# Rework of the start-up: bias loaded once and spread by matmul, halved weight loads, first casts and remainders moved later

A Trainium2 kernel in raw Bass, reviewed for correctness before it was run.

## The reference

~~~python
import numpy as np
import jax
import jax.numpy as jnp
def _softmax(x, axis=-1):
    return jax.nn.softmax(x, axis=axis)
def _gelu(x):
    return jax.nn.gelu(x, approximate=True)
def _silu(x):
    return jax.nn.silu(x)
def _sigmoid(x):
    return jax.nn.sigmoid(x)
def _layernorm(x, axis=-1, eps=1e-05):
    m = jnp.mean(x, axis=axis, keepdims=True)
    v = jnp.var(x, axis=axis, keepdims=True)
    return (x - m) / jnp.sqrt(v + eps)
def _scatter_add(tgt, idx, src, axis=0):
    return tgt.at[idx].add(src)
def _segment_sum(src, seg, n):
    return jax.ops.segment_sum(src, seg, n)
kernel_name = 'mk_cond_resid_d1_seqx_r2_45fdf4'
def setup_inputs(seed: int=0):
    np.random.seed(seed)
    _w = jnp.asarray
    def _rec_inputs():
        import jax
        import jax.numpy as jnp
        _rk = jax.random.key(seed)
        x = -0.000125 + 0.9999 * jax.random.normal(jax.random.fold_in(_rk, 1), (32, 512, 512), jnp.float32)
        _lenS = 512 - jax.random.randint(jax.random.fold_in(_rk, 7), (32,), 0, max(1, 512 // 4) + 1, jnp.int32)
        _lenS2 = 512 - jax.random.randint(jax.random.fold_in(_rk, 8), (32,), 0, max(1, 512 // 4) + 1, jnp.int32)
        cond_1024 = -0.00493535 + 1.00056 * jax.random.normal(jax.random.fold_in(_rk, 11), (32, 512), jnp.float32)
        return (x, cond_1024)
    x, cond_1024 = _rec_inputs()
    def _L0_cond_setup():
        import jax, jax.numpy as jnp
        import numpy as np
        import math
        N, T, D, H = (64, 256, 512, 512)
        key = jax.random.key(seed)
        k1, k2, k3, k4 = jax.random.split(key, 4)
        x = jax.random.normal(k1, (N, T, D), dtype=jnp.float32)
        h0 = jax.random.normal(k2, (N, H), dtype=jnp.float32)
        Wx = jax.random.normal(k3, (D, 4 * H), dtype=jnp.float32) / math.sqrt(D)
        Wh = jax.random.normal(k4, (H, 4 * H), dtype=jnp.float32) / math.sqrt(H)
        b = jnp.zeros((4 * H,), dtype=jnp.float32)
        return {'x': x, 'h0': h0, 'Wx': Wx, 'Wh': Wh, 'b': b}
    _L0_cond_all = _L0_cond_setup()
    _L0_cond_in = {k: v for k, v in _L0_cond_all.items() if k in ('Wx', 'Wh', 'b')}
    del _L0_cond_all
    return {'x': x, 'cond_1024': cond_1024, 'L0_cond_Wx': _L0_cond_in['Wx'], 'L0_cond_Wh': _L0_cond_in['Wh'], 'L0_cond_b': _L0_cond_in['b']}
def reference(x, cond_1024, L0_cond_Wx, L0_cond_Wh, L0_cond_b):
    import jax
    import jax.numpy as jnp
    def _L0_cond_ref(x, h0, Wx, Wh, b):
        import jax, jax.numpy as jnp
        import numpy as np
        import math
        N, T, D, H = (64, 256, 512, 512)
        Hdim = h0.shape[1]
        c0 = jnp.zeros_like(h0)
        xW = jnp.einsum('ntd,dk->tnk', x, Wx) + b
        def step(carry, xw_t):
            prev_h, prev_c = carry
            a = xw_t + prev_h @ Wh
            i = jax.nn.sigmoid(a[:, :Hdim])
            f = jax.nn.sigmoid(a[:, Hdim:2 * Hdim])
            o = jax.nn.sigmoid(a[:, 2 * Hdim:3 * Hdim])
            g = jnp.tanh(a[:, 3 * Hdim:])
            next_c = f * prev_c + i * g
            next_h = o * jnp.tanh(next_c)
            return ((next_h, next_c), next_h)
        _, hs = jax.lax.scan(step, (h0, c0), xW)
        return jnp.transpose(hs, (1, 0, 2))
    x = x + _L0_cond_ref(x, cond_1024, L0_cond_Wx, L0_cond_Wh, L0_cond_b)
    return x
_drawn_inputs = setup_inputs
def setup_inputs(seed=0):
    import zlib
    import numpy as np
    out = dict(_drawn_inputs(seed))
    spreads = {'L0_cond_b': (0.0, 0.1)}
    factors = {}
    for name, (base, spread) in spreads.items():
        noise = np.random.default_rng([zlib.crc32(name.encode()), seed]).standard_normal(out[name].shape)
        drawn = base * np.exp(spread * noise) if base else spread * noise
        out[name] = jnp.asarray(drawn.astype(out[name].dtype))
    for name, factor in factors.items():
        out[name] = (out[name] * factor).astype(out[name].dtype)
    return out
~~~

## The kernel before

This version passed the check below.

~~~python
from contextlib import ExitStack
import concourse.bass as bass
from concourse import mybir
ALU = mybir.AluOpType
ACT = mybir.ActivationFunctionType
F32 = mybir.dt.float32
F16 = mybir.dt.float16
P = 128
GATES = 4
WSCALE = 64.0
CHUNK = 8
GROUP = 4
SLOTS = 4
BODY = 4
PLAIN = 16
PAIR0, GROUP0 = PLAIN // 2, PLAIN // GROUP
P_A11, P_S1, P_S2, P_A12, P_S3, P_S4, P_A22 = range(7)
W_B11, W_B12, W_B21, W_B22 = P_A11, 7, P_A12, P_S4
EARLY, LATE = slice(0, 3), slice(3, 7)
W_PLACE = {W_B11: (0, 0), W_B12: (0, 1), W_B21: (2, 0), W_B22: (2, 1),
           P_S3: (2, 1), P_S1: (0, 1), P_S2: (0, 0), P_A22: (2, 0)}
FORMED = tuple((n, k) for n in (P_S3, P_S1, P_S2, P_A22) for k in range(2))
FORM_AT = (0, 1, 2, 2, 3, 4, 5, 6)
CAST_AT = (3, 4, 5, 6, 7, 8, 9, 10)
REST_AT = (6, 7, 8, 9, 10, 11, 12, 14)
BIAS_AT = 13
A11, S1, S2, A21, A12, S3, S4, A22 = range(8)
F_EARLY, F_LATE = slice(0, 3), slice(4, 8)
def lstm_residual(nc, x, h0, w_x, w_h, bias, out):
    N, T, D = x.shape
    H = h0.shape[1]
    J = D // P
    assert D == H and J * N == P and w_x.shape[1] == GATES * H
    G = GATES * P
    HALF = G // 2
    B = P // 2
    RING = CHUNK * SLOTS
    CHUNKS = T // CHUNK
    assert T % CHUNK == 0 and CHUNK == 2 * GROUP and CHUNKS > SLOTS and GROUP == 4 and BODY == 4
    X_DMA = 16 * J
    UNSCALE = 1.0 / WSCALE
    x_v = [x[:, :, j * P:(j + 1) * P] for j in range(J)]
    out_v = [out[:, :, j * P:(j + 1) * P] for j in range(J)]
    w_v = [w.rearrange("(p k) c -> k p c", k=J)[k] for w in (w_x, w_h) for k in range(J)]
    with ExitStack() as ctx:
        def sb(name, shape, dt):
            return ctx.enter_context(nc.sbuf_tensor(name, shape, dt))
        def psum(name, shape, dt):
            return ctx.enter_context(nc.psum_tensor(name, shape, dt))
        def sem(name):
            return ctx.enter_context(nc.semaphore(name))
        xw_hi = sb("xw_hi", [P, 8, 2, J, HALF], F16)
        xw_lo = sb("xw_lo", [P, 8, 2, J, HALF], F16)
        hw_hi = sb("hw_hi", [P, J, J, G], F16)
        hw_lo = sb("hw_lo", [P, J, J, G], F16)
        w_raw = sb("w_raw", [P, 2 * J, GATES * H], F32)
        bias_raw = sb("bias_raw", [P, G], F32)
        bias_diff = sb("bias_diff", [P, HALF], F32)
        zeros = sb("zeros", [P, G], F16)
        x_ring = sb("x_ring", [P, RING * P], F32)
        h0_raw = sb("h0_raw", [P, P], F32)
        x_now = sb("x_now", [P, GROUP * P], F32)
        x_blocks = sb("x_blocks", [P, 2, 2, 8, B], F32)
        xT_hi = sb("xT_hi", [P, 2, 7, B], F16)
        xT_lo = sb("xT_lo", [P, 2, 7, B], F16)
        xp_hi = sb("xp_hi", [P, GROUP, J, N], F16)
        xp_lo = sb("xp_lo", [P, GROUP, J, N], F16)
        s1t1 = sb("s1t1", [P, HALF], F32)
        h_hi = sb("h_hi", [P, P], F16)
        h_lo = sb("h_lo", [P, P], F16)
        h_full = sb("h_full", [P, GROUP, P], F32)
        hT_hi = sb("hT_hi", [P, P], F16)
        hT_lo = sb("hT_lo", [P, P], F16)
        i_f = sb("i_f", [P, 2 * P], F32)
        g_gate = sb("g_gate", [P, P], F32)
        o_gate = sb("o_gate", [P, P], F32)
        c_state = sb("c_state", [P, P], F32)
        i_g = sb("i_g", [P, P], F32)
        f_c = sb("f_c", [P, P], F32)
        tanh_c = sb("tanh_c", [P, P], F32)
        if_even = [psum(f"if_even{p}", [P, G], F32) for p in range(2)]
        if_odd = [psum(f"if_odd{p}", [P, G], F32) for p in range(2)]
        og_even = psum("og_even", [P, G], F32)
        og_odd = psum("og_odd", [P, G], F32)
        s1t1_sum = psum("s1t1_sum", [P, G], F32)
        plain_even = psum("plain_even", [P, G], F32)
        plain_odd = if_even[1]
        w_loaded = [sem(f"w_loaded{n}") for n in range(2 * J)]
        w_half_loaded = sem("w_half_loaded")
        bias_loaded = sem("bias_loaded")
        h0_loaded = sem("h0_loaded")
        x_first_loaded = sem("x_first_loaded")
        x_loaded = sem("x_loaded")
        out_stored = sem("out_stored")
        w_diff_ready = sem("w_diff_ready")
        xw_hi_ready = [sem(f"xw_hi_ready{n}") for n in range(8)]
        xw_lo_ready = [sem(f"xw_lo_ready{n}") for n in range(8)]
        hw_hi_ready = sem("hw_hi_ready")
        hw_lo_ready = sem("hw_lo_ready")
        bias_diff_ready = sem("bias_diff_ready")
        zeros_ready = sem("zeros_ready")
        banks_open = sem("banks_open")
        c_zeroed = sem("c_zeroed")
        x_now_ready = sem("x_now_ready")
        x_blocks_ready = sem("x_blocks_ready")
        xp_hi_ready = sem("xp_hi_ready")
        xp_ready = sem("xp_ready")
        plain_seeded = sem("plain_seeded")
        early_hi_ready = sem("early_hi_ready")
        early_ready = sem("early_ready")
        late_hi_ready = sem("late_hi_ready")
        late_ready = sem("late_ready")
        a11_done = sem("a11_done")
        s1_done = sem("s1_done")
        s2_done = sem("s2_done")
        s3_done = sem("s3_done")
        a22_done = sem("a22_done")
        seeded = sem("seeded")
        if_even_ready = sem("if_even_ready")
        s1t1_ready = sem("s1t1_ready")
        og_even_ready = sem("og_even_ready")
        og_odd_ready = sem("og_odd_ready")
        plain_gates_ready = sem("plain_gates_ready")
        if_gates_ready = sem("if_gates_ready")
        og_gates_ready = sem("og_gates_ready")
        if_ready = sem("if_ready")
        g_ready = sem("g_ready")
        o_ready = sem("o_ready")
        i_g_ready = sem("i_g_ready")
        c_ready = sem("c_ready")
        tanh_c_ready = sem("tanh_c_ready")
        h_hi_ready = sem("h_hi_ready")
        h_full_ready = sem("h_full_ready")
        h_lo_ready = sem("h_lo_ready")
        hT_hi_ready = sem("hT_hi_ready")
        hT_lo_ready = sem("hT_lo_ready")
        out_ready = sem("out_ready")
        block = ctx.enter_context(nc.Block())
        def steps(engine, step, body=CHUNK, begin=0):
            with nc.Fori(begin, T // body - 1, engines=(engine,), hint_back_edge=True) as c:
                for s in range(body):
                    step(c * body + s, s, body, c)
            for s in range(body):
                step(T - body + s, s, body - 1 - s, T // body - 1)
        def blocks_count(group, n):
            if isinstance(group, int) and group < GROUP0:
                return group * 2 + min(n, 2)
            return group * 6 + (n - 4 * GROUP0)
        def ring_of(group):
            return bass.ds(group % (RING // GROUP) * (GROUP * P), GROUP * P)
        def in_ring(j, slot, first=0, count=CHUNK):
            rows = x_ring[j * N:(j + 1) * N, bass.ds(slot * (CHUNK * P) + first * P, count * P)]
            return rows.rearrange("n (t f) -> n t f", f=P)
        def load_first(engine, j):
            engine.dma_start(in_ring(j, 0, 0, GROUP), x_v[j][:, 0:GROUP, :]).then_inc(x_first_loaded, 16)
        def load_bias(engine, j):
            src = bias.rearrange("(o g f) -> o g f", o=1, g=GATES)[:, :, j * P:(j + 1) * P]
            engine.dma_start(bias_raw[j * N:(j + 1) * N, :].rearrange("p (g f) -> p g f", g=GATES),
                             src.broadcast_to([N, GATES, P])).then_inc(bias_loaded, 16)
        @block.sync
        def _(sp):
            def load_x(slot, t0):
                for j in range(J):
                    sp.dma_start(in_ring(j, slot), x_v[j][:, bass.ds(t0, CHUNK), :]).then_inc(x_loaded, 16)
            def store(slot, t0, first=0, count=CHUNK):
                for j in range(J):
                    sp.dma_start(out_v[j][:, bass.ds(t0 + first, count), :],
                                 in_ring(j, slot, first, count)).then_inc(out_stored, 16)
            def chunk(c, loads=True):
                slot, t_out, t_in = c % SLOTS, c * CHUNK, (c + SLOTS) * CHUNK
                if not isinstance(c, int):
                    slot, t_out, t_in = sp.snap(slot), sp.snap(t_out), sp.snap(t_in)
                sp.wait_ge(out_ready, c * CHUNK + CHUNK)
                store(slot, t_out)
                if loads:
                    sp.wait_ge(x_loaded, (c + SLOTS) * X_DMA)
                    sp.wait_ge(out_stored, c * X_DMA + X_DMA)
                    load_x(slot, t_in)
            for j in range(J // 2):
                load_first(sp, j)
            for j in range(J // 2):
                load_bias(sp, j)
            for gates in range(2):
                cols = slice(gates * HALF * J, (gates + 1) * HALF * J)
                sp.dma_start(w_raw[:, 0, cols], w_v[0][:, cols]).then_inc((w_half_loaded, w_loaded[0])[gates], 16)
            for n in range(1, 2 * J):
                sp.dma_start(w_raw[:, n, :], w_v[n]).then_inc(w_loaded[n], 16)
            for j in range(J):
                sp.dma_start(in_ring(j, 0, GROUP, GROUP), x_v[j][:, GROUP:CHUNK, :]).then_inc(x_loaded, 16)
            for c in range(1, SLOTS):
                sp.wait_ge(x_loaded, c * X_DMA)
                load_x(c, c * CHUNK)
            with sp.Fori(0, CHUNKS - SLOTS) as c:
                chunk(c)
            for c in range(CHUNKS - SLOTS, CHUNKS - 1):
                chunk(c, loads=False)
            slot = (CHUNKS - 1) % SLOTS
            sp.wait_ge(out_ready, T - GROUP)
            store(slot, T - CHUNK, 0, GROUP)
            sp.wait_ge(out_ready, T - 1)
            store(slot, T - CHUNK, GROUP, GROUP - 1)
            sp.wait_ge(out_ready, T)
            sp.dma_start(out[:, T - 1, :].rearrange("n (j f) -> j n f", j=J),
                         x_ring[:, ((slot + 1) * CHUNK - 1) * P:(slot + 1) * CHUNK * P]).then_inc(out_stored, 16)
            sp.wait_ge(out_stored, (CHUNKS + 1) * X_DMA + 16)
        @block.tensor
        def _(pe):
            def product(bank, n, pair, first=0, last=6, start=False):
                for g in range(first, last):
                    part, k = divmod(g, 2)
                    x_part, w_part = ((xT_hi, xw_hi), (xT_hi, xw_lo), (xT_lo, xw_hi))[part]
                    for j in range(J):
                        mm = nc.tensor.matmul(bank[j * N:(j + 1) * N, 0:HALF], x_part[:, pair, n, k * N:(k + 1) * N],
                                              w_part[:, n, k, j, :], start=start and g == 0, stop=False,
                                              skip_group_check=True)
                return mm
            def recur_add(bank, half, hT, w, k):
                for j in range(J):
                    mm = nc.tensor.matmul(bank[j * N:(j + 1) * N, 0:HALF], hT[:, k * N:(k + 1) * N],
                                          w[:, k, j, half * HALF:(half + 1) * HALF],
                                          start=False, stop=False, skip_group_check=True)
                return mm
            def plain_bank(s):
                return plain_odd if s % 2 else plain_even
            def plain_add(bank, part, halves, w, slot, k):
                first, last = ((W_B11, W_B12), (W_B21, W_B22))[k // 2]
                blocks = slice(first, last + 1, last - first) if len(halves) == 2 else (first, last)[halves[0]]
                cols = slice(halves[0] * HALF, (halves[-1] + 1) * HALF)
                for j in range(J):
                    nc.tensor.matmul(bank[j * N:(j + 1) * N, cols], part[:, slot, k, :], w[:, blocks, k % 2, j, :],
                                     start=False, stop=False, skip_group_check=True)
            def banks_of(s):
                return (if_odd[s // 2 % 2], og_odd) if s % 2 else (if_even[s // 2 % 2], og_even)
            def plain(t):
                pe.wait_ge(plain_seeded, t + 1)
                pe.wait_ge(xp_ready, t + 1)
                for part, w in ((xp_hi, xw_hi), (xp_hi, xw_lo), (xp_lo, xw_hi)):
                    for k in range(J):
                        plain_add(plain_bank(t), part, (0, 1), w, t % GROUP, k)
            def plain_recur_add(bank, hT, w, k):
                for j in range(J):
                    mm = nc.tensor.matmul(bank[j * N:(j + 1) * N, :], hT[:, k * N:(k + 1) * N], w[:, k, j, :],
                                          start=False, stop=False, skip_group_check=True)
                return mm
            def plain_recur(t):
                pe.wait_ge(hT_hi_ready, t + 1)
                for w in (hw_hi, hw_lo):
                    for k in range(J):
                        plain_recur_add(plain_bank(t), hT_hi, w, k)
                pe.wait_ge(hT_lo_ready, t + 1)
                for k in range(J):
                    mm = plain_recur_add(plain_bank(t), hT_lo, hw_hi, k)
                mm.then_inc(plain_gates_ready, 1)
            def keep_going():
                for _ in range(3):
                    for j in range(J):
                        nc.tensor.matmul(s1t1_sum[j * N:(j + 1) * N, :], zeros[:, 0:N], zeros[:, :],
                                         start=True, stop=True)
            def first_step():
                bank = plain_even
                pe.wait_ge(plain_seeded, 1)
                pe.wait_ge(xp_ready, 1)
                for k in range(J):
                    for half in range(2):
                        n = ((W_B11, W_B12), (W_B21, W_B22))[k // 2][half]
                        pe.wait_ge(xw_hi_ready[n], k % 2 + 1)
                        plain_add(bank, xp_hi, (half,), xw_hi, 0, k)
                        plain_add(bank, xp_lo, (half,), xw_hi, 0, k)
                        pe.wait_ge(xw_lo_ready[n], k % 2 + 1)
                        plain_add(bank, xp_hi, (half,), xw_lo, 0, k)
                    keep_going()
                pe.wait_ge(hT_lo_ready, 1)
                for k in range(J):
                    pe.wait_ge(hw_hi_ready, (k + 1) * J)
                    plain_recur_add(bank, hT_hi, hw_hi, k)
                    plain_recur_add(bank, hT_lo, hw_hi, k)
                    if k == J - 1:
                        keep_going()
                    pe.wait_ge(hw_lo_ready, k + 1)
                    mm = plain_recur_add(bank, hT_hi, hw_lo, k)
                    if k < J - 1:
                        keep_going()
                mm.then_inc(plain_gates_ready, 1)
            def recur(t, s):
                now = t + 1 if isinstance(t, int) else pe.snap(t + 1)
                banks = banks_of(s)
                pe.wait_ge(hT_hi_ready, now)
                for half in range(2):
                    for w in (hw_hi, hw_lo):
                        for k in range(J):
                            recur_add(banks[half], half, hT_hi, w, k)
                    if not half:
                        pe.wait_ge(hT_lo_ready, now)
                    for k in range(J):
                        mm = recur_add(banks[half], half, hT_lo, hw_hi, k)
                    mm.then_inc((if_gates_ready, og_gates_ready)[half], 1)
            def open_pair(q, p):
                pe.wait_ge(seeded, q + (1 - PAIR0))
                pe.wait_ge(early_ready, q + (1 - PAIR0))
                product(if_odd[p], P_A11, p).then_inc(a11_done, 1)
            def middle(q, p):
                if isinstance(q, int) and q == PAIR0:
                    pe.wait_ge(xw_lo_ready[P_S1], 2)
                    pe.wait_ge(xw_lo_ready[P_S2], 2)
                else:
                    pe.wait_ge(s1t1_ready, q - PAIR0)
                product(s1t1_sum, P_S1, p, start=True).then_inc(s1_done, 1)
                pe.wait_ge(if_even_ready, q + (1 - PAIR0))
                product(if_odd[p], P_S2, p).then_inc(s2_done, 1)
                pe.wait_ge(late_ready, q + (1 - PAIR0))
                product(if_even[p], P_A12, p, last=3)
            def close_even(q, p):
                if isinstance(q, int) and q == PAIR0:
                    pe.wait_ge(xw_lo_ready[P_S3], 2)
                pe.wait_ge(og_even_ready, q + (1 - PAIR0))
                product(if_odd[p], P_S3, p).then_inc(s3_done, 1)
                product(if_even[p], P_A12, p, first=3)
                product(og_even, P_S4, p)
            def close_odd(q, p):
                pe.wait_ge(og_odd_ready, q + (1 - PAIR0))
                product(if_odd[p], P_A22, p).then_inc(a22_done, 1)
            def step(t, s, left, c, plain_steps=0):
                q, p = c * (BODY // 2) + s // 2, s // 2 % 2
                if plain_steps <= 0:
                    recur(t, s)
                elif t == 0:
                    first_step()
                else:
                    plain_recur(t)
                if plain_steps > 1:
                    plain(t + 1)
                if s % 2 == 0:
                    if left >= 3 and plain_steps <= 2:
                        middle(q + 1, 1 - p)
                    if plain_steps <= 0:
                        close_odd(q, p)
                else:
                    if left >= 2 and plain_steps <= 1:
                        close_even(q + 1, 1 - p)
                    if left >= 4 and plain_steps <= 3:
                        open_pair(q + 2, p)
            pe.wait_ge(zeros_ready, 1)
            for bank in (plain_even, *if_even, *if_odd, og_even, og_odd):
                mm = nc.tensor.matmul(bank[:, :], zeros[:, 0:P], zeros[:, :], start=True, stop=True)
            mm.then_inc(banks_open, 1)
            for t in range(PLAIN):
                step(t, t % BODY, BODY, t // BODY, PLAIN - t)
            pe.wait_ge(xw_lo_ready[P_A22], 2)
            steps(mybir.EngineType.PE, step, BODY, begin=PLAIN // BODY)
        @block.scalar
        def _(act):
            def seed(p):
                nc.scalar.activation(if_odd[p][:, 0:HALF], bias_raw[:, 0:HALF], ACT.Copy,
                                     scale=WSCALE).then_inc(seeded, 1)
            def seed_plain(t):
                nc.scalar.activation((plain_odd if t % 2 else plain_even)[:, :], bias_raw[:, :], ACT.Copy,
                                     scale=WSCALE).then_inc(plain_seeded, 1)
            def copy_even(q, p):
                act.wait_ge(a11_done, q + (1 - PAIR0))
                nc.scalar.activation(if_even[p][:, 0:HALF], if_odd[p][:, 0:HALF], ACT.Copy).then_inc(if_even_ready, 1)
            def copy_x(group):
                nc.scalar.activation(x_now[:, :], x_ring[:, ring_of(group)], ACT.Copy).then_inc(x_now_ready, 1)
            def cast_plain(t):
                act.wait_ge(x_blocks_ready, blocks_count(t // GROUP, 2))
                first = (A11, A21)[t % 2]
                nc.scalar.activation(xp_hi[:, t % GROUP, :, :].rearrange("p (h k) e -> p h (k e)", h=2),
                                     x_blocks[:, t // GROUP % 2, t // 2 % 2, first:first + 5:4, :],
                                     ACT.Copy).then_inc(xp_hi_ready, 1)
            def cast_early(group, pair):
                act.wait_ge(x_blocks_ready, blocks_count(group, 6))
                nc.scalar.activation(xT_hi[:, pair % 2, EARLY, :], x_blocks[:, pair // 2 % 2, pair % 2, F_EARLY, :],
                                     ACT.Copy).then_inc(early_hi_ready, 1)
            def cast_late(group, pair):
                act.wait_ge(x_blocks_ready, blocks_count(group, 6))
                nc.scalar.activation(xT_hi[:, pair % 2, LATE, :], x_blocks[:, pair // 2 % 2, pair % 2, F_LATE, :],
                                     ACT.Copy).then_inc(late_hi_ready, 1)
            def step(t, s, left, c):
                q, r = c * (CHUNK // 2) + s // 2, s // 2
                plain_steps = PLAIN - t if isinstance(t, int) else 0
                i_f_bank, og_bank = (if_odd[r % 2], og_odd) if s % 2 else (if_even[r % 2], og_even)
                if plain_steps > 0:
                    i_f_bank = plain_odd if s % 2 else plain_even
                    og_bank = i_f_bank[:, HALF:G]
                    act.wait_ge(plain_gates_ready, t + 1)
                else:
                    act.wait_ge(if_gates_ready, t + (1 - PLAIN))
                nc.scalar.activation(i_f[:, :], i_f_bank[:, 0:2 * P], ACT.Sigmoid,
                                     scale=UNSCALE).then_inc(if_ready, 1)
                if plain_steps <= 0:
                    act.wait_ge(og_gates_ready, t + (1 - PLAIN))
                nc.scalar.activation(g_gate[:, :], og_bank[:, P:2 * P], ACT.Tanh,
                                     scale=UNSCALE).then_inc(g_ready, 1)
                nc.scalar.activation(o_gate[:, :], og_bank[:, 0:P], ACT.Sigmoid,
                                     scale=UNSCALE).then_inc(o_ready, 1)
                if s % 2 and left >= 4 and plain_steps <= 3:
                    act.wait_ge(if_ready, t + 1)
                    seed(r % 2)
                act.wait_ge(c_ready, t + 1)
                nc.scalar.activation(tanh_c[:, :], c_state[:, :], ACT.Tanh).then_inc(tanh_c_ready, 1)
                if plain_steps > 2:
                    act.wait_ge(o_ready, t + 1)
                    seed_plain(t + 2)
                if plain_steps > GROUP:
                    cast_plain(t + GROUP)
                if s % 2:
                    if left >= 4 and plain_steps <= 3:
                        if plain_steps == 1:
                            act.wait_ge(o_ready, PLAIN)
                        copy_even(q + 2, r % 2)
                    if left >= 6 and plain_steps <= 5:
                        cast_early(c * 2 + (s + 5) // GROUP, r + 3)
                if s % GROUP == 0 and left >= CHUNK:
                    if s == 0:
                        act.wait_ge(x_loaded, (c + 2) * X_DMA)
                    act.wait_ge(x_blocks_ready, blocks_count(c * 2 + s // GROUP + 1, 6))
                    copy_x(c * 2 + s // GROUP + 2)
                if s % 2 == 0 and left >= 5 and plain_steps <= 4:
                    if plain_steps <= 0:
                        act.wait_ge(a22_done, q + (1 - PAIR0))
                    cast_late(c * 2 + (s + 4) // GROUP, r + 2)
                for piece, (n, k) in enumerate(FORMED):
                    if plain_steps > 0 and CAST_AT[piece] == t:
                        act.wait_ge(w_diff_ready, piece + 1)
                        split_x_hi(n, *W_PLACE[n], k)
            def split_hi(src, dst):
                return nc.scalar.activation(dst, src, ACT.Copy, scale=WSCALE)
            def split_x_hi(n, k0, gates, k):
                split_hi(w_raw[:, k0 + k, gates * HALF * J:(gates + 1) * HALF * J]
                         .rearrange("p (g j f) -> p g j f", g=2, j=J),
                         xw_hi[:, n, k, :, :].rearrange("p j (g f) -> p g j f", g=2)).then_inc(xw_hi_ready[n], 1)
            def split_h_hi(k):
                src = w_raw[:, J + k, :].rearrange("p (g j f) -> p j g f", g=GATES, j=J)
                dst = hw_hi[:, k, :, :].rearrange("p j (g f) -> p j g f", g=GATES)
                for j in range(J):
                    split_hi(src[:, j, :, :], dst[:, j, :, :]).then_inc(hw_hi_ready, 1)
            for j in range(J // 2, J):
                load_first(act, j)
            act.dma_start(h0_raw[:, :], h0.rearrange("n (j f) -> j n f", j=J)).then_inc(h0_loaded, 16)
            for j in range(J // 2, J):
                load_bias(act, j)
            act.preload_act_table_set("sigmoid_and_others")
            act.wait_ge(x_first_loaded, X_DMA)
            copy_x(0)
            for t in range(GROUP):
                cast_plain(t)
            act.wait_ge(bias_loaded, 16 * J)
            act.wait_ge(banks_open, 1)
            seed_plain(0)
            for k in range(J):
                for n in ((W_B11, W_B12), (W_B21, W_B22))[k // 2]:
                    act.wait_ge(w_half_loaded if n == W_B11 and k == 0 else w_loaded[k], 16)
                    split_x_hi(n, *W_PLACE[n], k % 2)
                if k == 2:
                    seed_plain(1)
            for k in range(J):
                act.wait_ge(w_loaded[J + k], 16)
                split_h_hi(k)
            act.wait_ge(x_loaded, X_DMA)
            act.wait_ge(x_blocks_ready, 2)
            copy_x(1)
            for t in range(PLAIN):
                step(t, t % CHUNK, CHUNK, t // CHUNK)
            steps(mybir.EngineType.Activation, step, begin=PLAIN // CHUNK)
        @block.vector
        def _(dve):
            def transpose_h(ready, part, to, done, count):
                dve.wait_ge(ready, count)
                nc.vector.transpose(to[:, :].rearrange("p (k e) -> p k e", k=J),
                                    part[:, :].rearrange("p (e k) -> p k e", k=J)).then_inc(done, 1)
            def transpose_x(group, g, odd):
                dve.wait_ge(x_now_ready, group + 1)
                src = x_now[:, :].rearrange("p (q s e k) -> p q s k e", q=2, s=2, k=J)
                first = (A11, A21)[odd]
                dst = x_blocks[:, g % 2, :, first:first + 5:4, :]
                nc.vector.transpose(dst, src[:, :, odd, :, :]).then_inc(x_blocks_ready, 1)
            def combine(group, g, to, a, b, op, after):
                blocks = x_blocks[:, g % 2, :, :, :]
                dve.wait_ge(x_blocks_ready, blocks_count(group, after))
                nc.vector.tensor_tensor(blocks[:, :, to, :], blocks[:, :, a, :], blocks[:, :, b, :],
                                        op).then_inc(x_blocks_ready, 1)
            def combine_first(group, g):
                combine(group, g, S1, A21, A22, ALU.add, 2)
                combine(group, g, S3, A11, A21, ALU.subtract, 2)
            def combine_rest(group, g):
                combine(group, g, S2, S1, A11, ALU.subtract, 3)
                combine(group, g, S4, A12, S2, ALU.subtract, 5)
            def rest_plain(t):
                dve.wait_ge(xp_hi_ready, t + 1)
                first = (A11, A21)[t % 2]
                lo, hi = [a[:, t % GROUP, :, :].rearrange("p (h k) e -> p h (k e)", h=2) for a in (xp_lo, xp_hi)]
                nc.vector.tensor_tensor(lo, x_blocks[:, t // GROUP % 2, t // 2 % 2, first:first + 5:4, :], hi,
                                        ALU.subtract).then_inc(xp_ready, 1)
            def rest_early(q, pair):
                dve.wait_ge(early_hi_ready, q + (1 - PAIR0))
                nc.vector.tensor_tensor(xT_lo[:, pair % 2, EARLY, :], x_blocks[:, pair // 2 % 2, pair % 2, F_EARLY, :],
                                        xT_hi[:, pair % 2, EARLY, :], ALU.subtract).then_inc(early_ready, 1)
            def rest_late(q, pair):
                dve.wait_ge(late_hi_ready, q + (1 - PAIR0))
                nc.vector.tensor_tensor(xT_lo[:, pair % 2, LATE, :], x_blocks[:, pair // 2 % 2, pair % 2, F_LATE, :],
                                        xT_hi[:, pair % 2, LATE, :], ALU.subtract).then_inc(late_ready, 1)
            def take_s1t1(q):
                if isinstance(q, int) and q == PAIR0:
                    dve.wait_ge(bias_diff_ready, 2)
                dve.wait_ge(s1_done, q + (1 - PAIR0))
                nc.vector.tensor_tensor(s1t1[:, :], s1t1_sum[:, 0:HALF], bias_diff[:, :],
                                        ALU.add).then_inc(s1t1_ready, 1)
            def fill_og_even(q, p):
                dve.wait_ge(s2_done, q + (1 - PAIR0))
                dve.wait_ge(s1t1_ready, q + (1 - PAIR0))
                nc.vector.tensor_tensor(og_even[:, 0:HALF], if_odd[p][:, 0:HALF], s1t1[:, :],
                                        ALU.add).then_inc(og_even_ready, 1)
            def fill_og_odd(q, p):
                dve.wait_ge(s3_done, q + (1 - PAIR0))
                nc.vector.tensor_tensor(og_odd[:, 0:HALF], if_odd[p][:, 0:HALF], s1t1[:, :],
                                        ALU.add).then_inc(og_odd_ready, 1)
            def add_out(group, first, count):
                ring = x_ring[:, bass.ds(group % (RING // GROUP) * (GROUP * P) + first * P, count * P)]
                nc.vector.tensor_tensor(ring, ring, h_full[:, first:first + count, :].rearrange("p r f -> p (r f)"),
                                        ALU.add).then_inc(out_ready, count)
            def step(t, s, left, c):
                q, r, group = c * (CHUNK // 2) + s // 2, s // 2, c * 2 + s // GROUP
                now = t + 1 if isinstance(t, int) else dve.snap(t + 1)
                h_now = h_full[:, s % GROUP, :]
                plain_steps = PLAIN - t if isinstance(t, int) else 0
                dve.wait_ge(if_ready, now)
                nc.vector.tensor_tensor(f_c[:, :], i_f[:, P:2 * P], c_state[:, :], ALU.mult)
                dve.wait_ge(g_ready, now)
                nc.vector.tensor_tensor(i_g[:, :], i_f[:, 0:P], g_gate[:, :], ALU.mult).then_inc(i_g_ready, 1)
                dve.wait_ge(i_g_ready, now)
                nc.vector.tensor_tensor(c_state[:, :], i_g[:, :], f_c[:, :], ALU.add).then_inc(c_ready, 1)
                if s % 2 == 0 and left >= 3 and plain_steps <= 2:
                    take_s1t1(q + 1)
                if s % 2 and left >= 2 and plain_steps <= 1:
                    dve.wait_ge(o_ready, now)
                    fill_og_odd(q + 1, (r + 1) % 2)
                dve.wait_ge(tanh_c_ready, now)
                if left:
                    nc.vector.tensor_tensor(h_hi[:, :], o_gate[:, :], tanh_c[:, :],
                                            ALU.mult).then_inc(h_hi_ready, 1)
                    transpose_h(h_hi_ready, h_hi, hT_hi, hT_hi_ready, t + 2)
                nc.vector.tensor_tensor(h_now, o_gate[:, :], tanh_c[:, :], ALU.mult).then_inc(h_full_ready, 1)
                dve.wait_ge(h_full_ready, now)
                if left:
                    nc.vector.tensor_tensor(h_lo[:, :], h_now, h_hi[:, :], ALU.subtract).then_inc(h_lo_ready, 1)
                    transpose_h(h_lo_ready, h_lo, hT_lo, hT_lo_ready, t + 2)
                if s % 2 == 0:
                    if left >= 3 and plain_steps <= 2:
                        fill_og_even(q + 1, (r + 1) % 2)
                    if left >= 5 and plain_steps <= 4:
                        rest_late(q + 2, r + 2)
                elif left >= 6 and plain_steps <= 5:
                    rest_early(q + 3, r + 3)
                if plain_steps > GROUP:
                    rest_plain(t + GROUP)
                if left >= CHUNK:
                    ahead, g = group + 2, s // GROUP
                    whole = not isinstance(ahead, int) or ahead >= GROUP0
                    if s % GROUP == 0:
                        transpose_x(ahead, g, 0)
                    if s % GROUP == 1:
                        transpose_x(ahead, g, 1)
                    if s % GROUP == 1 and whole:
                        combine_first(ahead, g)
                    if s % GROUP == 2 and whole:
                        combine_rest(ahead, g)
                if left == 1:
                    add_out(group, 0, GROUP - 1)
                elif left == 0:
                    add_out(group, GROUP - 1, 1)
                elif s % GROUP == GROUP - 1:
                    add_out(group, 0, GROUP)
                if plain_steps > 0 and t == BIAS_AT:
                    form_bias()
                for piece, (n, k) in enumerate(FORMED):
                    if plain_steps > 0 and FORM_AT[piece] == t:
                        form(n, k)
                    if plain_steps > 0 and REST_AT[piece] == t:
                        split_x_lo(n, *W_PLACE[n], k)
            def form_bias():
                dve.wait_ge(bias_loaded, 16 * J)
                nc.vector.tensor_tensor(bias_diff[:, :], bias_raw[:, HALF:G], bias_raw[:, 0:HALF],
                                        ALU.subtract).then_inc(bias_diff_ready, 1)
                dve.wait_ge(bias_diff_ready, 1)
                nc.vector.tensor_scalar(out=bias_diff[:, :], in0=bias_diff[:, :], scalar1=WSCALE, scalar2=None,
                                        op0=ALU.mult).then_inc(bias_diff_ready, 1)
            def form(n, k):
                k0, gates = W_PLACE[n]
                place = raw(k0 + k, gates)
                a, b, op, was, formed = {P_S3: (place, raw(k, 1), ALU.subtract, W_B22, 0),
                                         P_S1: (place, raw(k, 0), ALU.subtract, W_B12, k + 1),
                                         P_S2: (raw(2 + k, 1), place, ALU.add, W_B11, 2 + k + 1),
                                         P_A22: (place, raw(k, 0), ALU.subtract, W_B21, 4 + k + 1)}[n]
                dve.wait_ge(xw_hi_ready[was], k + 1)
                dve.wait_ge(xw_lo_ready[was], k + 1)
                if formed:
                    dve.wait_ge(w_diff_ready, formed)
                nc.vector.tensor_tensor(place, a, b, op).then_inc(w_diff_ready, 1)
            def split_lo(src, hi, lo):
                return nc.vector.scalar_tensor_tensor(out=lo, in0=src, scalar=WSCALE, in1=hi,
                                                      op0=ALU.mult, op1=ALU.subtract)
            def split_x_lo(n, k0, gates, k):
                dve.wait_ge(xw_hi_ready[n], k + 1)
                src = w_raw[:, k0 + k, :].rearrange("p (g j f) -> p g j f", g=GATES, j=J)
                hi = xw_hi[:, n, k, :, :].rearrange("p j (g f) -> p g j f", g=2)
                lo = xw_lo[:, n, k, :, :].rearrange("p j (g f) -> p g j f", g=2)
                for g in range(2):
                    v = split_lo(src[:, 2 * gates + g, :, :], hi[:, g, :, :], lo[:, g, :, :])
                v.then_inc(xw_lo_ready[n], 1)
            def split_h_lo(k):
                src = w_raw[:, J + k, :].rearrange("p (g j f) -> p j g f", g=GATES, j=J)
                hi = hw_hi[:, k, :, :].rearrange("p j (g f) -> p j g f", g=GATES)
                lo = hw_lo[:, k, :, :].rearrange("p j (g f) -> p j g f", g=GATES)
                for j in range(J):
                    dve.wait_ge(hw_hi_ready, k * J + j + 1)
                    v = split_lo(src[:, j, :, :], hi[:, j, :, :], lo[:, j, :, :])
                v.then_inc(hw_lo_ready, 1)
            def raw(k, gates):
                return w_raw[:, k, gates * HALF * J:(gates + 1) * HALF * J]
            nc.vector.memset(zeros[:, :], 0.0).then_inc(zeros_ready, 1)
            nc.vector.memset(c_state[:, :], 0.0).then_inc(c_zeroed, 1)
            transpose_x(0, 0, 0)
            transpose_x(0, 0, 1)
            for t in range(GROUP):
                rest_plain(t)
            dve.wait_ge(h0_loaded, 16)
            nc.vector.tensor_copy(h_hi[:, :], h0_raw[:, :]).then_inc(h_hi_ready, 1)
            transpose_h(h_hi_ready, h_hi, hT_hi, hT_hi_ready, 1)
            nc.vector.tensor_tensor(h_lo[:, :], h0_raw[:, :], h_hi[:, :], ALU.subtract).then_inc(h_lo_ready, 1)
            transpose_h(h_lo_ready, h_lo, hT_lo, hT_lo_ready, 1)
            for k in range(J):
                for n in ((W_B11, W_B12), (W_B21, W_B22))[k // 2]:
                    split_x_lo(n, *W_PLACE[n], k % 2)
            for k in range(J):
                split_h_lo(k)
            transpose_x(1, 1, 0)
            transpose_x(1, 1, 1)
            dve.wait_ge(c_zeroed, 1)
            for t in range(PLAIN):
                step(t, t % CHUNK, CHUNK, t // CHUNK)
            steps(mybir.EngineType.DVE, step, begin=PLAIN // CHUNK)
_INS = ['x', 'cond_1024', 'L0_cond_Wx', 'L0_cond_Wh', 'L0_cond_b']
def kernel(**inputs):
    import numpy as _np
    import concourse.bacc as _bacc
    from concourse import mybir as _mybir
    from concourse.bass_utils import run_bass_kernel_spmd as _run
    nc = _bacc.Bacc("TRN2", target_bir_lowering=False, num_devices=1)
    arrays, args = {}, []
    for name in _INS:
        a = _np.ascontiguousarray(inputs[name])
        arrays[f"in_{name}_dram"] = a
        args.append(nc.dram_tensor(f"in_{name}_dram", a.shape, _mybir.dt.from_np(a.dtype), kind="ExternalInput").ap())
    o = nc.dram_tensor("out_0_dram", inputs['x'].shape, _mybir.dt.float32, kind="ExternalOutput").ap()
    lstm_residual(nc, *args, o)
    r = _run(nc, [arrays], core_ids=[0])
    return r.results[0]["out_0_dram"]
~~~

## The change

The change shortens the time before the first recurrent step. The bias is fetched as four rows by a single DMA, scaled by 64 and spread over the partitions with fp32 matmuls into the two plain banks, and one copy of it is kept in `bias_scaled` for later seeds. The weight loads 0, 6 and 7 are split into halves, and the recurrent weights are split gate by gate so that work can begin on the first half. Only the x casts and remainders that steps 0 and 1 need stay early; the others, and the h0 preparation, fill later gaps.

~~~diff
--- before.py
+++ after.py
@@ -23,8 +23,9 @@
 FORM_AT = (0, 1, 2, 2, 3, 4, 5, 6)
 CAST_AT = (3, 4, 5, 6, 7, 8, 9, 10)
 REST_AT = (6, 7, 8, 9, 10, 11, 12, 14)
 BIAS_AT = 13
+HALVED = (0, 6, 7)
 A11, S1, S2, A21, A12, S3, S4, A22 = range(8)
 F_EARLY, F_LATE = slice(0, 3), slice(4, 8)
 def lstm_residual(nc, x, h0, w_x, w_h, bias, out):
     N, T, D = x.shape
@@ -53,9 +54,11 @@
         xw_lo = sb("xw_lo", [P, 8, 2, J, HALF], F16)
         hw_hi = sb("hw_hi", [P, J, J, G], F16)
         hw_lo = sb("hw_lo", [P, J, J, G], F16)
         w_raw = sb("w_raw", [P, 2 * J, GATES * H], F32)
-        bias_raw = sb("bias_raw", [P, G], F32)
+        bias_rows = sb("bias_rows", [P, G], F32)
+        spread = sb("spread", [P, P], F32)
+        bias_scaled = sb("bias_scaled", [P, G], F32)
         bias_diff = sb("bias_diff", [P, HALF], F32)
         zeros = sb("zeros", [P, G], F16)
         x_ring = sb("x_ring", [P, RING * P], F32)
         h0_raw = sb("h0_raw", [P, P], F32)
@@ -85,9 +88,14 @@
         s1t1_sum = psum("s1t1_sum", [P, G], F32)
         plain_even = psum("plain_even", [P, G], F32)
         plain_odd = if_even[1]
         w_loaded = [sem(f"w_loaded{n}") for n in range(2 * J)]
-        w_half_loaded = sem("w_half_loaded")
+        w_half_loaded = {n: sem(f"w_half_loaded{n}") for n in HALVED}
+        bias_cleared = sem("bias_cleared")
+        spread_zeroed = sem("spread_zeroed")
+        spread_ready = sem("spread_ready")
+        bias_spread = sem("bias_spread")
+        bias_ready = sem("bias_ready")
         bias_loaded = sem("bias_loaded")
         h0_loaded = sem("h0_loaded")
         x_first_loaded = sem("x_first_loaded")
         x_loaded = sem("x_loaded")
@@ -152,12 +160,10 @@
             rows = x_ring[j * N:(j + 1) * N, bass.ds(slot * (CHUNK * P) + first * P, count * P)]
             return rows.rearrange("n (t f) -> n t f", f=P)
         def load_first(engine, j):
             engine.dma_start(in_ring(j, 0, 0, GROUP), x_v[j][:, 0:GROUP, :]).then_inc(x_first_loaded, 16)
-        def load_bias(engine, j):
-            src = bias.rearrange("(o g f) -> o g f", o=1, g=GATES)[:, :, j * P:(j + 1) * P]
-            engine.dma_start(bias_raw[j * N:(j + 1) * N, :].rearrange("p (g f) -> p g f", g=GATES),
-                             src.broadcast_to([N, GATES, P])).then_inc(bias_loaded, 16)
+        def half_columns(gates):
+            return slice(gates * HALF * J, (gates + 1) * HALF * J)
         @block.sync
         def _(sp):
             def load_x(slot, t0):
                 for j in range(J):
@@ -177,15 +183,15 @@
                     sp.wait_ge(out_stored, c * X_DMA + X_DMA)
                     load_x(slot, t_in)
             for j in range(J // 2):
                 load_first(sp, j)
-            for j in range(J // 2):
-                load_bias(sp, j)
-            for gates in range(2):
-                cols = slice(gates * HALF * J, (gates + 1) * HALF * J)
-                sp.dma_start(w_raw[:, 0, cols], w_v[0][:, cols]).then_inc((w_half_loaded, w_loaded[0])[gates], 16)
-            for n in range(1, 2 * J):
-                sp.dma_start(w_raw[:, n, :], w_v[n]).then_inc(w_loaded[n], 16)
+            for n in range(2 * J):
+                if n in HALVED:
+                    for gates, done in enumerate((w_half_loaded[n], w_loaded[n])):
+                        cols = half_columns(gates)
+                        sp.dma_start(w_raw[:, n, cols], w_v[n][:, cols]).then_inc(done, 16)
+                else:
+                    sp.dma_start(w_raw[:, n, :], w_v[n]).then_inc(w_loaded[n], 16)
             for j in range(J):
                 sp.dma_start(in_ring(j, 0, GROUP, GROUP), x_v[j][:, GROUP:CHUNK, :]).then_inc(x_loaded, 16)
             for c in range(1, SLOTS):
                 sp.wait_ge(x_loaded, c * X_DMA)
@@ -231,9 +237,12 @@
                                      start=False, stop=False, skip_group_check=True)
             def banks_of(s):
                 return (if_odd[s // 2 % 2], og_odd) if s % 2 else (if_even[s // 2 % 2], og_even)
             def plain(t):
-                pe.wait_ge(plain_seeded, t + 1)
+                if t == 1:
+                    pe.wait_ge(bias_ready, 1)
+                else:
+                    pe.wait_ge(plain_seeded, t - 1)
                 pe.wait_ge(xp_ready, t + 1)
                 for part, w in ((xp_hi, xw_hi), (xp_hi, xw_lo), (xp_lo, xw_hi)):
                     for k in range(J):
                         plain_add(plain_bank(t), part, (0, 1), w, t % GROUP, k)
@@ -257,9 +266,8 @@
                         nc.tensor.matmul(s1t1_sum[j * N:(j + 1) * N, :], zeros[:, 0:N], zeros[:, :],
                                          start=True, stop=True)
             def first_step():
                 bank = plain_even
-                pe.wait_ge(plain_seeded, 1)
                 pe.wait_ge(xp_ready, 1)
                 for k in range(J):
                     for half in range(2):
                         n = ((W_B11, W_B12), (W_B21, W_B22))[k // 2][half]
@@ -270,9 +278,9 @@
                         plain_add(bank, xp_hi, (half,), xw_lo, 0, k)
                     keep_going()
                 pe.wait_ge(hT_lo_ready, 1)
                 for k in range(J):
-                    pe.wait_ge(hw_hi_ready, (k + 1) * J)
+                    pe.wait_ge(hw_hi_ready, (k + 1) * GATES)
                     plain_recur_add(bank, hT_hi, hw_hi, k)
                     plain_recur_add(bank, hT_lo, hw_hi, k)
                     if k == J - 1:
                         keep_going()
@@ -342,20 +350,26 @@
             pe.wait_ge(zeros_ready, 1)
             for bank in (plain_even, *if_even, *if_odd, og_even, og_odd):
                 mm = nc.tensor.matmul(bank[:, :], zeros[:, 0:P], zeros[:, :], start=True, stop=True)
             mm.then_inc(banks_open, 1)
+            pe.wait_ge(spread_ready, J)
+            pe.wait_ge(bias_loaded, 16)
+            for bank in (plain_even, plain_odd):
+                for j in range(J):
+                    mm = nc.tensor.matmul(bank[j * N:(j + 1) * N, :], spread[:, j * N:(j + 1) * N], bias_rows[:, :],
+                                          start=False, stop=False, skip_group_check=True)
+            mm.then_inc(bias_spread, 1)
             for t in range(PLAIN):
                 step(t, t % BODY, BODY, t // BODY, PLAIN - t)
             pe.wait_ge(xw_lo_ready[P_A22], 2)
             steps(mybir.EngineType.PE, step, BODY, begin=PLAIN // BODY)
         @block.scalar
         def _(act):
             def seed(p):
-                nc.scalar.activation(if_odd[p][:, 0:HALF], bias_raw[:, 0:HALF], ACT.Copy,
-                                     scale=WSCALE).then_inc(seeded, 1)
+                nc.scalar.activation(if_odd[p][:, 0:HALF], bias_scaled[:, 0:HALF], ACT.Copy).then_inc(seeded, 1)
             def seed_plain(t):
-                nc.scalar.activation((plain_odd if t % 2 else plain_even)[:, :], bias_raw[:, :], ACT.Copy,
-                                     scale=WSCALE).then_inc(plain_seeded, 1)
+                nc.scalar.activation((plain_odd if t % 2 else plain_even)[:, :], bias_scaled[:, :],
+                                     ACT.Copy).then_inc(plain_seeded, 1)
             def copy_even(q, p):
                 act.wait_ge(a11_done, q + (1 - PAIR0))
                 nc.scalar.activation(if_even[p][:, 0:HALF], if_odd[p][:, 0:HALF], ACT.Copy).then_inc(if_even_ready, 1)
             def copy_x(group):
@@ -424,37 +438,41 @@
                         split_x_hi(n, *W_PLACE[n], k)
             def split_hi(src, dst):
                 return nc.scalar.activation(dst, src, ACT.Copy, scale=WSCALE)
             def split_x_hi(n, k0, gates, k):
-                split_hi(w_raw[:, k0 + k, gates * HALF * J:(gates + 1) * HALF * J]
-                         .rearrange("p (g j f) -> p g j f", g=2, j=J),
+                split_hi(w_raw[:, k0 + k, half_columns(gates)].rearrange("p (g j f) -> p g j f", g=2, j=J),
                          xw_hi[:, n, k, :, :].rearrange("p j (g f) -> p g j f", g=2)).then_inc(xw_hi_ready[n], 1)
             def split_h_hi(k):
-                src = w_raw[:, J + k, :].rearrange("p (g j f) -> p j g f", g=GATES, j=J)
-                dst = hw_hi[:, k, :, :].rearrange("p j (g f) -> p j g f", g=GATES)
-                for j in range(J):
-                    split_hi(src[:, j, :, :], dst[:, j, :, :]).then_inc(hw_hi_ready, 1)
+                src = w_raw[:, J + k, :].rearrange("p (g j f) -> p g j f", g=GATES, j=J)
+                dst = hw_hi[:, k, :, :].rearrange("p j (g f) -> p g j f", g=GATES)
+                for g in range(GATES):
+                    if J + k in HALVED and g < GATES // 2:
+                        act.wait_ge(w_half_loaded[J + k], 16)
+                    else:
+                        act.wait_ge(w_loaded[J + k], 16)
+                    split_hi(src[:, g, :, :], dst[:, g, :, :]).then_inc(hw_hi_ready, 1)
             for j in range(J // 2, J):
                 load_first(act, j)
+            act.wait_ge(bias_cleared, 1)
+            act.dma_start(bias_rows[::N, :].rearrange("j (g f) -> j g f", g=GATES),
+                          bias.rearrange("(g j f) -> j g f", g=GATES, j=J)).then_inc(bias_loaded, 16)
             act.dma_start(h0_raw[:, :], h0.rearrange("n (j f) -> j n f", j=J)).then_inc(h0_loaded, 16)
-            for j in range(J // 2, J):
-                load_bias(act, j)
             act.preload_act_table_set("sigmoid_and_others")
             act.wait_ge(x_first_loaded, X_DMA)
             copy_x(0)
-            for t in range(GROUP):
-                cast_plain(t)
-            act.wait_ge(bias_loaded, 16 * J)
-            act.wait_ge(banks_open, 1)
-            seed_plain(0)
             for k in range(J):
                 for n in ((W_B11, W_B12), (W_B21, W_B22))[k // 2]:
-                    act.wait_ge(w_half_loaded if n == W_B11 and k == 0 else w_loaded[k], 16)
+                    act.wait_ge(w_half_loaded[0] if n == W_B11 and k == 0 else w_loaded[k], 16)
                     split_x_hi(n, *W_PLACE[n], k % 2)
+                    if n == W_B11 and k < 2:
+                        cast_plain(k)
+                if k == 0:
+                    act.wait_ge(bias_spread, 1)
+                    nc.scalar.activation(bias_scaled[:, :], plain_odd[:, :], ACT.Copy).then_inc(bias_ready, 1)
                 if k == 2:
-                    seed_plain(1)
+                    cast_plain(2)
+                    cast_plain(3)
             for k in range(J):
-                act.wait_ge(w_loaded[J + k], 16)
                 split_h_hi(k)
             act.wait_ge(x_loaded, X_DMA)
             act.wait_ge(x_blocks_ready, 2)
             copy_x(1)
@@ -499,9 +517,9 @@
                 nc.vector.tensor_tensor(xT_lo[:, pair % 2, LATE, :], x_blocks[:, pair // 2 % 2, pair % 2, F_LATE, :],
                                         xT_hi[:, pair % 2, LATE, :], ALU.subtract).then_inc(late_ready, 1)
             def take_s1t1(q):
                 if isinstance(q, int) and q == PAIR0:
-                    dve.wait_ge(bias_diff_ready, 2)
+                    dve.wait_ge(bias_diff_ready, 1)
                 dve.wait_ge(s1_done, q + (1 - PAIR0))
                 nc.vector.tensor_tensor(s1t1[:, :], s1t1_sum[:, 0:HALF], bias_diff[:, :],
                                         ALU.add).then_inc(s1t1_ready, 1)
             def fill_og_even(q, p):
@@ -549,8 +567,11 @@
                     if left >= 5 and plain_steps <= 4:
                         rest_late(q + 2, r + 2)
                 elif left >= 6 and plain_steps <= 5:
                     rest_early(q + 3, r + 3)
+                if plain_steps == PLAIN:
+                    rest_plain(2)
+                    rest_plain(3)
                 if plain_steps > GROUP:
                     rest_plain(t + GROUP)
                 if left >= CHUNK:
                     ahead, g = group + 2, s // GROUP
@@ -576,14 +597,11 @@
                         form(n, k)
                     if plain_steps > 0 and REST_AT[piece] == t:
                         split_x_lo(n, *W_PLACE[n], k)
             def form_bias():
-                dve.wait_ge(bias_loaded, 16 * J)
-                nc.vector.tensor_tensor(bias_diff[:, :], bias_raw[:, HALF:G], bias_raw[:, 0:HALF],
+                dve.wait_ge(bias_ready, 1)
+                nc.vector.tensor_tensor(bias_diff[:, :], bias_scaled[:, HALF:G], bias_scaled[:, 0:HALF],
                                         ALU.subtract).then_inc(bias_diff_ready, 1)
-                dve.wait_ge(bias_diff_ready, 1)
-                nc.vector.tensor_scalar(out=bias_diff[:, :], in0=bias_diff[:, :], scalar1=WSCALE, scalar2=None,
-                                        op0=ALU.mult).then_inc(bias_diff_ready, 1)
             def form(n, k):
                 k0, gates = W_PLACE[n]
                 place = raw(k0 + k, gates)
                 a, b, op, was, formed = {P_S3: (place, raw(k, 1), ALU.subtract, W_B22, 0),
@@ -606,31 +624,38 @@
                 for g in range(2):
                     v = split_lo(src[:, 2 * gates + g, :, :], hi[:, g, :, :], lo[:, g, :, :])
                 v.then_inc(xw_lo_ready[n], 1)
             def split_h_lo(k):
-                src = w_raw[:, J + k, :].rearrange("p (g j f) -> p j g f", g=GATES, j=J)
-                hi = hw_hi[:, k, :, :].rearrange("p j (g f) -> p j g f", g=GATES)
-                lo = hw_lo[:, k, :, :].rearrange("p j (g f) -> p j g f", g=GATES)
-                for j in range(J):
-                    dve.wait_ge(hw_hi_ready, k * J + j + 1)
-                    v = split_lo(src[:, j, :, :], hi[:, j, :, :], lo[:, j, :, :])
+                src = w_raw[:, J + k, :].rearrange("p (g j f) -> p g j f", g=GATES, j=J)
+                hi = hw_hi[:, k, :, :].rearrange("p j (g f) -> p g j f", g=GATES)
+                lo = hw_lo[:, k, :, :].rearrange("p j (g f) -> p g j f", g=GATES)
+                for g in range(GATES):
+                    dve.wait_ge(hw_hi_ready, k * GATES + g + 1)
+                    v = split_lo(src[:, g, :, :], hi[:, g, :, :], lo[:, g, :, :])
                 v.then_inc(hw_lo_ready, 1)
             def raw(k, gates):
                 return w_raw[:, k, gates * HALF * J:(gates + 1) * HALF * J]
             nc.vector.memset(zeros[:, :], 0.0).then_inc(zeros_ready, 1)
+            nc.vector.memset(bias_rows[:, :], 0.0).then_inc(bias_cleared, 1)
+            nc.vector.memset(spread[:, :], 0.0).then_inc(spread_zeroed, 1)
             nc.vector.memset(c_state[:, :], 0.0).then_inc(c_zeroed, 1)
+            dve.wait_ge(spread_zeroed, 1)
+            for j in range(J):
+                nc.vector.memset(spread[j * N:j * N + 1, j * N:(j + 1) * N], WSCALE).then_inc(spread_ready, 1)
             transpose_x(0, 0, 0)
             transpose_x(0, 0, 1)
-            for t in range(GROUP):
-                rest_plain(t)
-            dve.wait_ge(h0_loaded, 16)
-            nc.vector.tensor_copy(h_hi[:, :], h0_raw[:, :]).then_inc(h_hi_ready, 1)
-            transpose_h(h_hi_ready, h_hi, hT_hi, hT_hi_ready, 1)
-            nc.vector.tensor_tensor(h_lo[:, :], h0_raw[:, :], h_hi[:, :], ALU.subtract).then_inc(h_lo_ready, 1)
-            transpose_h(h_lo_ready, h_lo, hT_lo, hT_lo_ready, 1)
             for k in range(J):
                 for n in ((W_B11, W_B12), (W_B21, W_B22))[k // 2]:
                     split_x_lo(n, *W_PLACE[n], k % 2)
+                    if n == W_B11 and k < 2:
+                        rest_plain(k)
+                if k == 2:
+                    dve.wait_ge(h0_loaded, 16)
+                    nc.vector.tensor_copy(h_hi[:, :], h0_raw[:, :]).then_inc(h_hi_ready, 1)
+                    transpose_h(h_hi_ready, h_hi, hT_hi, hT_hi_ready, 1)
+                    nc.vector.tensor_tensor(h_lo[:, :], h0_raw[:, :], h_hi[:, :],
+                                            ALU.subtract).then_inc(h_lo_ready, 1)
+                    transpose_h(h_lo_ready, h_lo, hT_lo, hT_lo_ready, 1)
             for k in range(J):
                 split_h_lo(k)
             transpose_x(1, 1, 0)
             transpose_x(1, 1, 1)
~~~

## The check

The check is the build for the chip, then a run in the instruction-level simulator with its race detector on. The run must end, and the outputs must be finite and agree with the reference within bounds. The ways it can end:

A. it passes
B. a data race: two accesses to the same memory (SBUF, PSUM or DRAM) that nothing orders, a PSUM bank conflict among them
C. a semaphore race: a wait that different increments can meet, or an increment or clear that is not ordered with a wait and can change what the wait sees
D. deadlock or hang: instructions wait on each other for ever, whether the build finds the cycle, the simulator stops, or the run times out
E. NaN or inf turns up in an output or on the way
F. wrong values: finite, but they differ from the reference by more than the check allows
G. a read of memory that was never written or still holds another tile's data, or an access out of bounds
H. the build refuses the kernel: no space, an operand or instruction that the hardware rules do not allow, or a check of the builder such as low-precision accumulation
I. the chip stops the program with an error

## The review, before the run

**Bias path.** DVE clears `bias_rows`, and ACT waits `bias_cleared` before its DMA. PE waits `spread_ready` (4 increments, J = 4) and `bias_loaded` 16. Row `j*N` of `spread` holds 64 in columns `j*N:(j+1)*N`, so the product is 64·bias[g,j,f] on the 32 partitions of group j. This is the old layout. The memset over `spread` is ordered before the four small ones by `spread_zeroed`. The banks were opened by zero matmuls, so `start=False` adds to zero.

**plain_odd.** ACT reads it after `bias_spread`. PE adds to it in `plain(1)` only after `bias_ready` 1. Meanwhile PE writes `plain_even` and `s1t1_sum`, which are other banks. Safe.

**bias_scaled.** ACT writes it and later reads it in `seed_plain(2)`. The wait `o_ready, t + 1` lies between and covers it. `form_bias` waits `bias_ready`, and `bias_diff_ready` now counts to 1, as `take_s1t1` expects.

**plain_seeded.** The first increment is now `seed_plain(2)`; `plain(t)` waits `t - 1`, so t = 2 waits for 1. Counts match through t = 15.

**Weights.** `w_half_loaded[n]` covers columns 0:1024, which are gates 0 and 1; `w_loaded[n]` covers the rest. `split_h_hi` waits accordingly. `hw_hi_ready` rises by 4 per k, matching `(k + 1) * GATES` and `k * GATES + g + 1`.

**Deadlock.** ACT waits `bias_spread` after both first weight splits. PE reaches that increment without needing a later ACT instruction. `plain(2)` needs `xp_ready` 3 from DVE step 0, which does not depend on it. No cycle.

**Space.** The SBUF total rises from 208896 to 211456 bytes per partition, against about 212,800. It is tight but fits. PSUM still uses 8 banks. `bias_rows[::N, :]` steps partitions in dim 0 of a DMA, which should be accepted.

**xp_hi, xp_lo.** The order 0, 1, 2, 3, 4 is kept on both engines. `cast_plain(4)` reuses slot 0 after `plain_gates_ready` 1 and `c_ready` 1. Safe.

**x_blocks: the least trusted place.** Formerly `rest_plain(0..3)` ran long before step 0. Now step 0 runs `rest_plain(2)`, `rest_plain(3)`, `rest_plain(4)` and then `transpose_x(2, 0, 0)`.

`rest_plain(2)` reads `x_blocks[:, 0, 1, 0:5:4, :]`. The transpose writes `x_blocks[:, 0, :, 0:5:4, :]`, which contains those bytes. Both run on DVE.

The waits between them are `xp_hi_ready` 4, `xp_hi_ready` 5 and `x_now_ready` 3, all incremented by ACT. In step 0 ACT's own waits are `plain_gates_ready` 1, `c_ready` 1, `o_ready` 1, `x_loaded` and `x_blocks_ready` 4. Each of these is met by work before `rest_plain(2)`. Nothing waits on `xp_ready` 3, so only program order on DVE separates the read from the overwrite.

The rest of the kernel never leaves such a pair to program order. ACT waits `if_ready` before `seed` overwrites a bank that ACT itself read. It waits `o_ready` before `seed_plain`, and again before the special `copy_even` at t = 15. `form` waits `xw_lo_ready` and `w_diff_ready` before overwriting what DVE itself read. Elsewhere in the loop an own-semaphore wait such as `i_g_ready` always falls between. That suggests the detector counts a read and a later write on one engine as unordered without a semaphore. If it does, this pair is reported; if it exempts them, the values are right and the kernel passes.

`rest_plain(3)` reads slots 3 and 7, rewritten only in step 1 after `i_g_ready`. It is safe.

**Numerics.** Scaling by 64 is exact, and differencing after scaling equals scaling after differencing.

Chances: A 34%, B 53%, C 2%, D 2%, E 1%, F 2%, G 1%, H 4%, I 1%.

Forecast: B

## The result

The version failed with a data race.

~~~text
RaceCondition: Single-core race (core 0)
WRITE(x_blocks) without proper synchronization with prior op READ(x_blocks) which is DVE instruction #59, but this WRITE is only synchronized with DVE instructions through #57.
Prior Instruction I-4135 : DVE TensorTensor wait:S[xp_hi_ready]>=3 out=[dt.float16@xp_lo_set+256:[[512, 128], [1, 128]]] in=[dt.float32@x_blocks_set+512:[[2048, 128], [256, 2], [1, 64]], dt.float16@xp_hi_set+256:[[512, 128], [1, 128]]] op=AluOpType.subtract  update:S[xp_ready]++1
Current Instruction I-4141 : DVE StreamTranspose wait:S[x_now_ready]>=3 out=[dt.float32@x_blocks_set:[[2048, 128], [256, 4], [1, 64]]] in=[dt.float32@x_now_set:[[512, 128], [256, 2], [1, 4], [4, 32]]]  update:S[x_blocks_ready]++1
~~~

## The repair

A later version passed the same check. Against the failing version:

~~~diff
--- before.py
+++ after.py
@@ -571,6 +571,7 @@
                 if plain_steps == PLAIN:
                     rest_plain(2)
                     rest_plain(3)
+                    dve.wait_ge(xp_ready, GROUP)
                 if plain_steps > GROUP:
                     rest_plain(t + GROUP)
                 if left >= CHUNK:
~~~

## Why

**Fault.** The change took the remainders of steps 2 and 3 out of the start-up loop `for t in range(GROUP): rest_plain(t)`. It put them into DVE's step 0, under `if plain_steps == PLAIN:`. In that same step, `transpose_x(ahead, g, 0)` overwrites the blocks that `rest_plain(2)` reads.

**The two accesses.**
- The prior instruction writes `xp_lo_set+256`. One slot holds J·N = 128 elements, so this is slot 2, and `xp_hi_ready` at 3 agrees: it is `rest_plain(2)`.
- It reads `x_blocks` at 512 in runs 256 apart, which gives elements 512–575 and 768–831.
- The current instruction waits `x_now_ready` at 3, so its group is 2, and its output starts at element 0, so `odd` is 0: it is `transpose_x(2, 0, 0)`.
- It writes four runs of 64 at 0, 256, 512 and 768. The last two are the runs just read.

**Instruction numbers.** These count DVE compute instructions in code order, from 1.
- The start-up issues 50: eight memsets, two transposes, sixteen splits for x, two remainders, four h0 instructions, sixteen splits for h and two transposes.
- In step 0, `f_c` is 51, `i_g` 52, `c_state` 53, `h_hi` 54, its transpose 55, `h_now` 56, `h_lo` 57 and its transpose 58.
- `rest_plain(2)` is 59, `rest_plain(3)` 60, `rest_plain(4)` 61 and the overwriting transpose 62.

**Why "through #57".** The last wait on DVE's own work before 62 is in `transpose_h(h_lo_ready, h_lo, ...)`, and it covers 57. The later waits are on `xp_hi_ready` and `x_now_ready`, which ACT increments. By then ACT has waited no further into DVE's stream than `c_ready` 1, which is 53. So #57 is the limit, and the read at 59 lies beyond it.

**Why the old place was clean.** Before the change, all four remainders ran before the h0 preparation and all of step 0. DVE then waited on its own `h_hi_ready`, `h_lo_ready`, `i_g_ready` and others before the transpose. The remaining in-loop call, `rest_plain(t + GROUP)`, reads the other half of `x_blocks` from the one transposed in its step: at t = 0 it reads half 1 while half 0 is written.

`rest_plain(3)` was not at risk. Its blocks, 3 and 7, are overwritten in step 1, after that step's `i_g_ready` wait.

**Repair.** The single added line is `dve.wait_ge(xp_ready, GROUP)`. Only `rest_plain` increments `xp_ready`. Four calls precede the line, so the value 4 requires all four to have completed, the read at 59 included. The line stands before the transpose in DVE's stream, so the overwrite is now ordered by a semaphore. That is a real ordering, not a suppression of the check. DVE also waits for `rest_plain(3)`, which the message does not require.

No other line differs and the later version passed. The bias spreading, the halved weight loads, the gate-by-gate splits and the moved casts therefore stand unchanged in a version that passes.

**Not settled.** The failing run stopped at the race, so it does not show whether its values would have been right. The numbering rule is inferred from the count, which meets both 59 and 57.

## On a chip

Whether a chip would give wrong values here is not shown, since there is no chip run. The Trainium skill's page "TensorE: Matmul & The Clock Gate" gives VectorE a strict FIFO queue, and its page "VectorE: DVE Perf Modes" measures stale data for a same-engine read after a write with no semaphore between. Neither measures an overwrite of data that an earlier instruction of the same engine read, here with two instructions between.

## The review in hindsight

The review was right and named the exact pair. The deciding step was to list the waits between `rest_plain(2)` and `transpose_x(2, 0, 0)` and find them "all incremented by ACT". It then followed ACT's own waits back to work before `rest_plain(2)`. Comparison with the kernel's other overwrites, such as `o_ready` before `seed_plain`, led it to expect that the detector wants a semaphore even within one engine. It was also right to clear `rest_plain(3)` by the `i_g_ready` wait of step 1.

One sentence is loose: "Nothing waits on `xp_ready` 3". PE does, in `plain(2)`, as the review itself says under Deadlock. What holds is narrower: neither DVE nor ACT waits on it, and no chain leads from PE's wait back to this transpose. The conclusion stands.

## What to carry to other kernels

When a read is moved later in an engine's stream, find the next overwrite of those bytes and list every wait that now lies between. In this check, program order on the vector engine did not count as ordering between a read and a later overwrite. A wait on another engine's semaphore can help only if that engine had itself waited, directly or through other engines, for something at or after the read in the reading engine's stream. Work out element offsets on both sides, since the neighbouring call `rest_plain(3)` touched other blocks, which are overwritten after a wait that was already there.
